# A change to a kernel

A Trainium2 kernel in raw Bass. Each change is traced through the code before it is run; then its result is given, and at the end why.

## The inputs

From the reference program:

~~~python
kernel_name = 'mk_xattn_ffn_d1_seqx_r2_3bbf11'
~~~

The reference program's inputs, by name, type and shape:

~~~text
x: float32 [8, 512, 512]
ctx_1024: float32 [8, 512, 512]
mask_BxS2_bf1: bool [8, 512]
L0_xattn_Wq: float32 [512, 512]
L0_xattn_bq: float32 [512]
L0_xattn_Wk: float32 [512, 512]
L0_xattn_bk: float32 [512]
L0_xattn_Wv: float32 [512, 512]
L0_xattn_bv: float32 [512]
L0_xattn_Wo: float32 [512, 512]
L0_xattn_bo: float32 [512]
L0_ffn_Ws: float32 [512, 8]
L0_ffn_bs: float32 [8]
L0_ffn_W1: float32 [8, 512, 2048]
L0_ffn_b1: float32 [8, 2048]
L0_ffn_W2: float32 [8, 2048, 512]
L0_ffn_b2: float32 [8, 512]
~~~

## The kernel

This version passes the check below. Parts that the changes do not touch are left out, as marked.

~~~python
import itertools
from contextlib import ExitStack
import concourse.bass as bass
from concourse import mybir
F32 = mybir.dt.float32
F32R = mybir.dt.float32r
BF16 = mybir.dt.bfloat16
F16 = mybir.dt.float16
I32 = mybir.dt.int32
U8 = mybir.dt.uint8
ALU = mybir.AluOpType
ACT = mybir.ActivationFunctionType
AX = mybir.AxisListType
P = 128
QUAD = 32
BANK = 512
MASKED = 2.0 ** 100
B, S, D = 8, 512, 512
H, DH = 16, 32
E, F = 8, 2048
N = B * S
# ... lines 22 to 25 left out
NT = N // P
HG = P // DH
GB = H // HG
NG = B * GB
NGEN = 8
# ... lines 31 to 47 left out
    def wait_ge(self, sem, value):
        if self.passed.get(id(sem), 0) < value:
            self.engine.wait_ge(sem, value)
            self.passed[id(sem)] = value
# ... lines 52 to 55 left out
        self.after, self.line = after, line
# ... lines 57 to 61 left out
        self.parts = {}
        self.lines = {}
    def add(self, engine, step, at, after=(), line=None, takes=None, frees=None, cost=None):
        line = (engine, line or step[0])
        part = Part(engine, step, at + LAG.get(line, 0), cost or COST[engine][step[0]], after, line, takes, frees)
# ... lines 67 to 142 left out
        self.steps = []
# ... lines 144 to 358 left out
def attention_agenda():
# ... lines 360 to 365 left out
    slots = [("wo", c) for c in range(DC)]
# ... lines 367 to 402 left out
        i, before = g - 2, (g - 2) % GB
# ... lines 404 to 517 left out
def attention_moe_kernel(nc, x, ctx_T, mask, Wq, bq, Wk, bk, Wv, bv, Wo, bo,
# ... lines 519 to 526 left out
    with ExitStack() as top:
        def sem(name):
            return top.enter_context(nc.semaphore(name))
        def sb(scope, name, shape, dt=F32):
            return scope.enter_context(nc.sbuf_tensor(name, shape, dt))
        ps_gen = [top.enter_context(nc.psum_tensor(f"ps_gen{i}", [P, BANK], F32)) for i in range(NGEN)]
        ident = sb(top, "ident", [P, P])
        probs = sb(top, "probs", [P, NT, E])
# ... lines 535 to 556 left out
        bs_b = sb(p1, "bs_b", [P, E])
# ... lines 558 to 575 left out
        max_rows = [by_row[n * QUAD:n * QUAD + HG * TB, :] for n in range(2)]
        p1.close()
        FB = 2 * P
        NPIECE = F // FB
        NF = F // P
        TT = K // P
        PIECES = E * NPIECE
# ... lines 583 to 591 stand in the diff
        w2_raw = [sb(p3, f"w2_raw{i}", [P, 2, D]) for i in range(NR)]
        w1s = [[sb(p3, f"w1_{k}{i}", [P, DC, FB], F32R) for k in ("hi", "lo")] for i in range(NR)]
        w2s = [[sb(p3, f"w2_{k}{i}", [P, 2, D], F32R) for k in ("hi", "lo")] for i in range(NR)]
        b1_cols = sb(p3, "b1_cols", [P, P])
        ones_h = sb(p3, "ones_h", [P, P], BF16)
        tri = sb(p3, "tri", [P, P], BF16)
        after = sb(p3, "after", [P, P], BF16)
# ... lines 599 to 608 stand in the diff
        b2_b = [sb(p3, f"b2_b{i}", [P, D]) for i in range(2)]
        gel_tail = [[sb(p3, f"gel_tail_{k}{i}", [P, K], F32R) for k in ("hi", "lo")] for i in range(2)]
        b2_scaled = [sb(p3, f"b2_scaled{i}", [P, D]) for i in range(TT)]
# ... lines 612 to 614 left out
        blk = [sb(p3, f"blk{i}", [P, B_N, P]) for i in range(2)]
        idx = sb(p3, "idx", [P, E, TT], I32)
        idx_part = sb(p3, "idx_part", [P, E, B_N], I32)
        prob_of = sb(p3, "prob_of", [P, 2 * TT, E])
        turned = [sb(p3, f"turned{i}", [P, DC, P]) for i in range(2)]
        thr = sb(p3, "thr", [P, E], I32)
        cand = sb(p3, "cand", [P, 24], I32)
        cnt = sb(p3, "cnt", [P, 24])
        okc = sb(p3, "okc", [P, 24])
        ind = sb(p3, "ind", [P, 576], BF16)
        marks = sb(p3, "marks", [P, E, 2, NT], BF16)
        totals = sb(p3, "totals", [P, 3 * P], BF16)
        ranked = sb(p3, "ranked", [P, 6, 2, NT])
        slot_i = sb(p3, "slot_i", [P, E, NT], I32)
        low_i = sb(p3, "low_i", [P, E, NT], I32)
        high_i = sb(p3, "high_i", [P, E, NT], I32)
        low_h = sb(p3, "low_h", [P, E, NT], F16)
        high_h = sb(p3, "high_h", [P, E, NT], F16)
        hot_a = sb(p3, "hot_a", [P, NT * 2 * A_N], F16)
# ... lines 634 to 638 left out
        ps_den, ps_first = ps_gen[NGEN - 2], ps_gen[NGEN - 1]
# ... lines 640 to 674 left out
        s_tables, s_offsets, s_sel = sem("s_tables"), sem("s_offsets"), sem("s_sel")
        s_asked, s_counted = sem("s_asked"), sem("s_counted")
        s_marked, s_totalled, s_totals, s_ranked = sem("s_marked"), sem("s_totalled"), sem("s_totals"), sem("s_ranked")
# ... lines 678 to 693 left out
        def full(*key):
            i, _, fill = agenda.bank[key]
            return s_full[i], fill + 1
        def drained(*key):
            i, use, _ = agenda.bank[key]
            return s_drained[i], use + 1
        def free(*key):
            i, use, _ = agenda.bank[key]
# ... lines 702 to 740 left out
        def hnT_of(n):
            return hnT if n < NT - TB else v_sb[:, n - (NT - TB), :].rearrange("p (c t) -> p c t", c=DC)
        def wide_rt(t):
            return t[:, :].rearrange("p (t a) -> p t a", a=1).to_broadcast([P, TB, E])
# ... lines 745 to 747 left out
        def pick(w, part, h):
            return qst[2][:, 2 * "kq".index(w) + part, h * P:(h + 1) * P]
# ... lines 750 to 758 left out
        def kept(w, g, part):
            return qk_rows["qk".index(w), g % 2, part]
        def kept_rows(w, g, part):
            return kept(w, g, part).rearrange("(h d) s -> d h s", d=DH)
        x1_stored = [(s_x1_store[i], 16 * agenda.residuals[i]) for i in range(NX)]
        hn_stored = [(s_hn_store[i], 16 * agenda.residuals[i]) for i in range(NX)] + [(s_probs_store, 16 * B)]
        projections_done = [full("proj", "q", NG - 1), full("proj", "k", NG - 1), full("v", B - 1, TB - 1)]
# ... lines 766 to 776 stand in the diff
            return TT + ex * (TT + NQ)
        def turned_of(ex, r):
            if ex == 0:
# ... lines 780 to 794 left out
        order = [(ex, j) for ex in range(E) for j in range(NF)]
# ... lines 796 to 799 left out
        def three(psum, pairs, e):
            n = len(pairs)
            for i, ((wh, wl), (mh, ml)) in enumerate(pairs):
                e.matmul(psum, lhsT=wh, rhs=mh, start=(i == 0), stop=False)
                e.matmul(psum, lhsT=wh, rhs=ml, start=False, stop=False)
                last = e.matmul(psum, lhsT=wl, rhs=mh, start=False, stop=(i == n - 1))
            return last
        def sync_program(e):
# ... lines 808 to 817 left out
            def load_b2(ex):
# ... lines 819 to 821 left out
                e.dma_start(b2_b[k][:, :], b2[ex:ex + 1, :].to_broadcast([P, D])).then_inc(s_b2[k], 16)
            for kind, *at in agenda.order["sync"]:
                if kind == "first":
                    what, t = at
                    src = (x_tok if what == "x" else ctx_T[0])[t * P:(t + 1) * P, :]
                    e.dma_start(tile_in(what, 0, t), src).then_inc(s_first_in[what][t], 16)
                elif kind == "small":
                    e.dma_start(ws_sb[:, :, 0:E], Ws.rearrange("(c p) n -> p c n", p=P)).then_inc(s_small_in, 16)
                    e.dma_start(bs_b[:, :], bs.rearrange("(a n) -> a n", a=1).to_broadcast([P, E])).then_inc(s_small_in, 16)
                    e.dma_start(bo_b[:, :], bo.rearrange("(a n) -> a n", a=1).to_broadcast([P, D])).then_inc(s_small_in, 16)
# ... lines 832 to 858 left out
                elif kind == "mask_row":
# ... lines 860 to 865 left out
                    src = raw(mask_rows[b:b + 1, :]).rearrange("p (a n) -> p a n", a=1).to_broadcast([1, HG, S])
                    e.dma_start(raw(kst[k][ROW_MASK:ROW_MASK + 1, :, :]), src).then_inc(s_mask_row[k], 16)
# ... lines 868 to 916 left out
                elif kind == "choice_out":
# ... lines 918 to 920 left out
                    e.dma_start(dst, probs[:, b * TB:(b + 1) * TB, :]).then_inc(s_probs_store, 16)
            on.wait_ge(s_asked, 1)
# ... lines 923 to 929 left out
        def gpsimd_program(e):
# ... lines 931 to 936 left out
            def slot_free(key):
# ... lines 938 to 948 left out
                else:
                    on.wait_ge(*full("route", *at))
                    on.wait_ge(s_hn_store[residual_slot(*at)], 16 * agenda.residual_no[tuple(at)])
            e.memset(ident[:, :], 0.0).then_inc(s_ident, 1)
            on.wait_ge(s_ident, 1)
            e.affine_select(out=ident[:, :], in_=ident[:, :], compare_op=ALU.not_equal, fill=1.0, base=0,
                            pattern=[[-1, P]], channel_multiplier=1).then_inc(s_ident, 1)
            e.memset(half[:, :], -0.5).then_inc(s_ident, 1)
            for kind, *at in agenda.order["pool"]:
# ... lines 958 to 980 left out
                elif kind == "small":
                    on.wait_ge(s_ones_rows[0], 2)
                    e.memset(ws_sb[:, :, E:QUAD], 0.0).then_inc(s_ws0, 1)
                elif kind == "load":
# ... lines 985 to 987 left out
                    src = (x_tok if what == "x" else ctx_T.rearrange("b d s -> (b d) s"))[(b * TB + t) * P:(b * TB + t + 1) * P, :]
                    e.dma_start(tile_in(what, b, t), src).then_inc(s_x_in[agenda.slot[key]], 16)
# ... lines 990 to 1007 left out
                elif kind == "recip":
# ... lines 1009 to 1013 left out
                    e.tensor_copy(rden_wide[:, :, :].rearrange("p t (h d) -> p t h d", d=DH),
                                  rden[:, :].rearrange("p (h t d) -> p t h d", t=TB, d=1).to_broadcast([P, TB, HG, DH])
# ... lines 1016 to 1024 left out
                elif kind == "tables":
                    for s, value in projections_done:
                        on.wait_ge(s, value)
                    n = 0
                    def made(instruction):
                        nonlocal n
# ... lines 1031 to 1040 stand in the diff
                    made(e.memset(ones_h[:, :], 1.0))
                    made(e.affine_select(out=tri[:, :], in_=ones_h[:, :], compare_op=ALU.is_ge, fill=0.0,
                                         base=0, pattern=[[1, P]], channel_multiplier=-1))
                    made(e.memset(after[:, :], 0.0))
                    for n4 in range(4):
                        c = slice(n4 * NT, (n4 + 1) * NT)
                        made(e.affine_select(out=after[c, c], in_=ones_h[c, c], compare_op=ALU.is_gt, fill=0.0,
                                             base=0, pattern=[[1, NT]], channel_multiplier=-1))
                    for n2 in range(2):
                        made(e.memset(after[2 * n2 * NT:(2 * n2 + 1) * NT, (2 * n2 + 1) * NT:(2 * n2 + 2) * NT], 1.0))
                    assert n == TABLES
            def gather(ex):
# ... lines 1053 to 1059 left out
                else:
                    if ex >= 3:
                        on.wait_ge(s_tr, TT * (ex - 1))
                    for n in range(B_N):
# ... lines 1064 to 1074 left out
            for ex in range(E):
# ... lines 1076 to 1090 left out
                if ex == E - 2:
                    for tt in range(TT):
                        on.wait_ge(s_idx, idx_done(E - 1))
                        on.wait_ge(s_y, TT * (E - 1))
                        for other in range(TT):
                            on.wait_ge(s_add[other], 16 * (E - 1))
                        e.indirect_dma_start(y_sb[tt][:, :], None, out_tok,
                                             bass.IndirectOffsetOnAxis(ap=idx[:, E - 1, tt:tt + 1], axis=0)).then_inc(s_sum_in[tt], 16)
            for tt in range(TT):
                on.wait_ge(s_add[tt], 16 * E)
        def scalar_program(e):
            on = Waiter(e)
            for kind, *at in agenda.order["act"]:
# ... lines 1104 to 1125 left out
                elif kind == "proj" and at[2] == DC - 1:
                    w, g, _ = at
# ... lines 1128 to 1147 left out
                elif kind == "sum":
                    g, h, t = at
                    c = slice(h * TB + t, h * TB + t + 1)
                    psum = ps("max", g, h, t)
# ... lines 1152 to 1201 left out
            def rows_hi(ex, tt):
                r = ex * TT + tt
                on.wait_ge(s_tr, r + 1)
                if ex >= 2:
                    on.wait_ge(s_up, NF * (ex - 1))
                e.activation(hT[ex % 2][0][:, :, tt * P:(tt + 1) * P], turned_of(ex, r), ACT.Copy).then_inc(s_hT_hi, 1)
# ... lines 1208 to 1218 left out
            for tt in range(TT):
                rows_hi(0, tt)
            gelu(0)
            for i, (ex, j) in enumerate(order):
# ... lines 1223 to 1229 left out
                if j == NF - 1 and ex < E - 1:
                    on.wait_ge(*prob_landed(ex))
                    for tt in range(TT):
                        on.wait_ge(s_yb, TT * ex + tt + 1)
# ... lines 1234 to 1241 stand in the diff
                turn, i = agenda.ln_turn[key], stat_slot(key)
                e.bn_stats(stat[i][:, :], src).then_inc(s_ln, 1)
                on.wait_ge(s_ln, 3 * turn + 1)
# ... lines 1245 to 1251 left out
            for kind, *at in agenda.order["dve"]:
# ... lines 1253 to 1259 left out
                elif kind == "turn_lo":
                    b, t = at
                    hi, lo = xT
                    cols = slice(t * P, (t + 1) * P)
# ... lines 1264 to 1271 left out
                elif kind == "tables":
                    on.wait_ge(s_tables, TABLES)
# ... lines 1274 to 1292 left out
                elif kind == "bias":
# ... lines 1294 to 1298 left out
                    e.tensor_tensor(bias_q[:, :, :], bias_cols[:, 0:DC].rearrange("p (b c) -> p b c", b=1).to_broadcast([P, B, DC]),
                                    keep[:, :].rearrange("p (b c) -> p b c", c=1).to_broadcast([P, B, DC]), ALU.mult).then_inc(s_any, 1)
# ... lines 1301 to 1397 left out
                elif kind == "x1_norm":
# ... lines 1399 to 1403 left out
                    else:
                        if t < TB - 2:
                            on.wait_ge(s_av, NPAIR * NG)
                        else:
                            on.wait_ge(*full("back", b - 1, TB - 1))
                            on.wait_ge(s_x1, NT)
                        on.wait_ge(s_x1_kept, t + 1)
                        normalise(("x1", b, t), ps("out", b, t)[:, :], drained_sem("out", b, t), hn_tile(b, t))
                elif kind == "back":
# ... lines 1413 to 1415 left out
                    parts = ps("back", b, t)[:, 0:P].rearrange("p (c w) -> p w c", w=QUAD)[:, 0:E, :]
                    e.reduce_sum(probs[:, n, :], parts, AX.X).then_inc(drained_sem("back", b, t), 1)
                    on.wait_ge(*drained("back", b, t))
                    e.tensor_tensor(probs[:, n, :], probs[:, n, :], bs_b[:, :], ALU.add).then_inc(s_lg, 1)
# ... lines 1420 to 1426 left out
                elif kind == "choice":
                    b, = at
                    v = probs[:, b * TB:(b + 1) * TB, :]
# ... lines 1430 to 1435 left out
            n_sel = 0
            def mark():
                nonlocal n_sel
                n_sel += 1
                return s_sel, 1
            def start_search():
                e.memset(thr[:, :], 0).then_inc(*mark())
            def ask(group, k):
                ne, nc_ = len(group), 1 << BITS[group]
                if k == 0:
                    e.memset(cnt[:, :], float(K)).then_inc(*mark())
                cand_v = cand[:, 0:ne * nc_].rearrange("p (e j) -> p e j", j=nc_)
                ind_v = ind[:, 0:NT * ne * (nc_ - 1)].rearrange("p (t e j) -> p t e j", e=ne, j=nc_ - 1)
                on.wait_ge(s_offsets, 2)
                on.wait_ge(s_sel, n_sel)
                e.tensor_tensor(cand_v, offsets[group][:, k:k + 1, :].to_broadcast([P, ne, nc_]),
# ... lines 1452 to 1461 stand in the diff
                    e.tensor_tensor(ind[:, 0:NT // 2 * n], ind[:, 0:NT // 2 * n], ind[:, NT // 2 * n:NT * n], ALU.add).then_inc(*mark())
                    on.wait_ge(s_sel, n_sel)
                    e.tensor_tensor(ind[:, 0:NT // 4 * n], ind[:, 0:NT // 4 * n], ind[:, NT // 4 * n:NT // 2 * n], ALU.add).then_inc(s_asked, 1)
            def answer(group, k):
                ne, nc_ = len(group), 1 << BITS[group]
# ... lines 1467 to 1473 stand in the diff
                e.scalar_tensor_tensor(okc_v, cnt_v, float(K), cand_v.bitcast(F32), ALU.is_ge, ALU.mult).then_inc(*mark())
                on.wait_ge(s_sel, n_sel)
                e.reduce_max(thr[:, group[0]:group[0] + ne].bitcast(F32), okc_v, AX.X).then_inc(*mark())
            def mark_chosen(group):
                ne, e0 = len(group), group[0]
                wide_thr = thr[:, e0:e0 + ne].bitcast(F32).rearrange("p (e a) -> p e a", a=1).to_broadcast([P, ne, NT])
                mine = probs[:, :, e0:e0 + ne].rearrange("p t e -> p e t")
                on.wait_ge(s_sel, n_sel)
# ... lines 1482 to 1495 stand in the diff
                on.wait_ge(s_sel, n_sel)
                e.tensor_single_scalar(low_i[:, c, :], slot_i[:, c, :], A_N - 1, ALU.bitwise_and).then_inc(*mark())
                t_low = n_sel
                e.tensor_single_scalar(high_i[:, c, :], slot_i[:, c, :], 5, ALU.arith_shift_right).then_inc(*mark())
                t_high = n_sel
                on.wait_ge(s_sel, t_low)
                e.tensor_copy(low_h[:, c, :], low_i[:, c, :]).then_inc(*mark())
                on.wait_ge(s_sel, t_high)
                e.tensor_copy(high_h[:, c, :], high_i[:, c, :]).then_inc(*mark())
            def hot_view(tile, ne, width):
                return tile[:, 0:NT * ne * width].rearrange("p (t e a) -> p t e a", e=ne, a=width)
            def hot_low(exps):
                ne, e0 = len(exps), exps[0]
                on.wait_ge(s_listed, listed_before(exps))
                on.wait_ge(s_sel, n_sel)
                e.tensor_tensor(hot_view(hot_a, ne, A_N),
                                low_h[:, e0:e0 + ne, :].rearrange("p e (t a) -> p t e a", a=1).to_broadcast([P, NT, ne, A_N]),
                                dig_a[:, :].rearrange("p (t e a) -> p t e a", t=1, e=1).to_broadcast([P, NT, ne, A_N]),
                                ALU.is_equal).then_inc(*mark())
# ... lines 1515 to 1520 stand in the diff
                                ALU.is_equal).then_inc(*mark())
                on.wait_ge(s_sel, n_sel)
                e.tensor_tensor(hot_view(hot_b, ne, B_N), hot_view(hot_b, ne, B_N),
                                tok[:, :].rearrange("p (t e a) -> p t e a", e=1, a=1).to_broadcast([P, NT, ne, B_N]),
                                ALU.mult).then_inc(s_hot, 1)
            def write_idx(exps):
# ... lines 1527 to 1536 stand in the diff
                if round_at(i - 1) is not None:
                    answer(REST, round_at(i - 1))
                if round_at(i) is not None:
                    ask(REST, round_at(i))
                if i == MARK_AT:
                    mark_chosen(REST)
                if i == MARK_AT + 1:
                    keep_totals(REST)
                if i == MARK_AT + 2:
# ... lines 1546 to 1559 stand in the diff
                answer(FIRST, k)
            mark_chosen(FIRST)
            keep_totals(FIRST)
            slots(FIRST)
# ... lines 1564 to 1569 stand in the diff
                on.wait_ge(s_blk[ex % 2], 16 * B_N * ((ex + 1) // 2))
                on.wait_ge(s_hT_lo, r - 1)
                e.transpose(turned[r % 2][:, :, :].rearrange("p c (a i) -> p a c i", i=QUAD),
                            blk[ex % 2][:, n * tt:n * (tt + 1), :].rearrange("p a (c d) -> p a c d", d=QUAD)).then_inc(s_tr, 1)
            def rows_lo(ex, tt):
                r = ex * TT + tt
                cols = slice(tt * P, (tt + 1) * P)
                on.wait_ge(s_hT_hi, r + 1)
                if ex >= 2:
                    on.wait_ge(s_up, NF * (ex - 1))
                hi, lo = hT[ex % 2]
                e.tensor_tensor(lo[:, :, cols], turned_of(ex, r), raw(hi[:, :, cols]), ALU.subtract).then_inc(s_hT_lo, 1)
# ... lines 1582 to 1602 left out
                e.tensor_tensor(w1s[n][1][:, :, :], w1_raw[n][:, :, :], raw(w1s[n][0][:, :, :]), ALU.subtract).then_inc(s_split_early, 1)
            def early_w2_lo(n):
                on.wait_ge(s_split_act, 2 * n + 2)
                e.tensor_tensor(w2s[n][1][:, :, :], w2_raw[n][:, :, :], raw(w2s[n][0][:, :, :]), ALU.subtract).then_inc(s_split_early, 1)
# ... lines 1607 to 1621 stand in the diff
                        on.wait_ge(*prob_landed(ex))
                        on.wait_ge(s_sum_b2, tt + 1)
                        on.wait_ge(s_add[tt], 16 * ex)
                        e.scalar_tensor_tensor(y_out[tt][:, :], ps_y[tt], prob(ex, tt), b2_scaled[tt][:, :],
                                               ALU.mult, ALU.add).then_inc(s_yb, 1)
                elif j == NF - 1:
                    on.wait_ge(s_b2[ex % 2], 16 * (ex // 2 + 1))
                    for tt in range(TT):
                        if tt < TT - 1:
                            on.wait_ge(s_y_full, (TT - 1) * ex + tt + 1)
                        else:
                            on.wait_ge(s_down, NF * (ex + 1))
# ... lines 1634 to 1637 left out
                if BODY - TT <= i < BODY:
                    tt = i - (BODY - TT)
                    on.wait_ge(s_b2_scaled, tt + 1)
                    on.wait_ge(s_sum_in[tt], 16)
# ... lines 1642 to 1651 stand in the diff
            for kind, *at in agenda.order["pe"]:
                if kind == "turn":
                    b, t = at
                    psum, tile = ps("turn", b, t), tile_in("x", b, t)
                    on.wait_ge(*free("turn", b, t))
                    on.wait_ge(s_norm_x, b * TB + t + 1)
                    for c in range(DC):
                        last = e.transpose(psum[:, c * P:(c + 1) * P], tile[:, c * P:(c + 1) * P], ident[:, :])
                    last.then_inc(full_sem("turn", b, t), 1)
# ... lines 1661 to 1668 left out
                elif kind == "v":
                    b, t = at
                    cols = slice(t * P, (t + 1) * P)
# ... lines 1672 to 1677 left out
                elif kind == "proj":
# ... lines 1679 to 1681 left out
                    psum = ps("proj", w, g)[:, :]
                    src = xT if w == "q" else cT
# ... lines 1684 to 1696 left out
                    last = e.matmul(psum, lhsT=wl, rhs=src[0][:, i, :], start=False, stop=(i == DC - 1))
                    if i == DC - 1:
                        last.then_inc(full_sem("proj", w, g), 1)
# ... lines 1700 to 1727 left out
                elif kind == "rden":
# ... lines 1729 to 1731 left out
                    for t in range(TB):
                        last = e.transpose(ps("rden", g)[:, t * P:(t + 1) * P], rden_wide[:, t, :], ident[:, :])
                    last.then_inc(full_sem("rden", g), 1)
# ... lines 1735 to 1741 left out
                elif kind == "att":
# ... lines 1743 to 1749 left out
                    for kt, h in itertools.product(tiles, range(HG)):
                        last = e.matmul(ps("att", g)[h * DH:(h + 1) * DH, :], lhsT=v_sb[:, kt, (c4 * HG + h) * DH:(c4 * HG + h + 1) * DH],
                                        rhs=p_ring[((g * KT + kt) * HG + h) % NP_][:, :], start=(kt == 0), stop=(kt == KT - 1))
                    last.then_inc(s_av, 1)
                elif kind in ("outa", "osum", "out"):
# ... lines 1755 to 1763 left out
                    for c in range(first, stop):
# ... lines 1765 to 1767 left out
                        last = e.matmul(ps(*key)[:, :], lhsT=ol, rhs=w_hi["o"][:, c, :], start=False, stop=(c in (GB // 2 - 1, GB - 1)))
# ... lines 1769 to 1771 left out
                    else:
                        last.then_inc(full_sem(*key), 1)
                elif kind == "route":
# ... lines 1775 to 1778 left out
                    for c in range(DC):
                        last = e.transpose(ps("route", b, t)[:, c * P:(c + 1) * P], tile[:, c * P:(c + 1) * P], ident[:, :])
                    last.then_inc(full_sem("route", b, t), 1)
                elif kind == "logits":
# ... lines 1783 to 1788 left out
                    for c in range(DC):
                        last = e.matmul(ps("logits", b, t)[c * QUAD:(c + 1) * QUAD, 0:P], lhsT=ws_sb[:, c, :], rhs=own[:, c, :],
                                        start=True, stop=True)
                    last.then_inc(full_sem("logits", b, t), 1)
# ... lines 1793 to 1797 left out
            def count(group, k):
                ne, nc_ = len(group), 1 << BITS[group]
                part = NT // 4 * ne * (nc_ - 1)
# ... lines 1801 to 1830 stand in the diff
                a = hot_a[:, 0:NT * ne * A_N].rearrange("p (t m) -> p t m", t=NT)
                b = hot_b[:, 0:NT * ne * B_N].rearrange("p (t m) -> p t m", t=NT)
                on.wait_ge(s_hot, listed_before(exps) + 1)
# ... lines 1834 to 1840 stand in the diff
                    count(REST, round_at(i - 1))
                if i == MARK_AT + 1:
# ... lines 1843 to 1852 stand in the diff
                    keep_busy(4)
            total(FIRST)
# ... lines 1855 to 1861 stand in the diff
                    on.wait_ge(s_hT_lo, tt - 1)
                on.wait_ge(s_rows[tt], 16)
                for c in range(DC):
                    last = e.transpose(ps_tr[tt % 2][:, c * P:(c + 1) * P], rows[tt][:, c * P:(c + 1) * P], ident[:, :])
                last.then_inc(s_tr, 1)
            def up(m):
                ex, j = divmod(m, NF)
                n = m // 2
                w = w1s[n % NR]
                col = slice((j % 2) * P, (j % 2 + 1) * P)
# ... lines 1872 to 1878 left out
            def down_tile(m, tt):
                ex, j = divmod(m, NF)
# ... lines 1881 to 1883 left out
                c = slice(tt * P, (tt + 1) * P)
# ... lines 1885 to 1891 left out
            def down(m):
                ex, j = divmod(m, NF)
                for tt in range(TT):
                    last = down_tile(m, tt)
                    if j == NF - 1 and tt < TT - 1:
                        last.then_inc(s_y_full, 1)
                last.then_inc(s_down, 1)
            def up_half(m, n2, high):
                w = w1s[0]
                col = slice(m * P, (m + 1) * P)
                toks = slice(n2 * (K // 2), (n2 + 1) * (K // 2))
                psum = ps_up[m][:, toks]
                if high:
                    on.wait_ge(s_hT_hi, 2 * n2 + 2)
                    on.wait_ge(s_split_act, 1)
                    for c in range(DC):
                        e.matmul(psum, lhsT=w[0][:, c, col], rhs=hT[0][0][:, c, toks], start=(c == 0), stop=False)
                    return
                on.wait_ge(s_hT_lo, 2 * n2 + 2)
                for c in range(DC):
                    e.matmul(psum, lhsT=w[0][:, c, col], rhs=hT[0][1][:, c, toks], start=False, stop=False)
                on.wait_ge(*w1_split(0))
                for c in range(DC):
                    last = e.matmul(psum, lhsT=w[1][:, c, col], rhs=hT[0][0][:, c, toks], start=False, stop=(c == DC - 1))
                if n2 == 1:
# ... lines 1917 to 1922 stand in the diff
            turn_rows(3)
            up_half(1, 0, True)
            up_half(0, 0, False)
            up_half(1, 0, False)
# ... lines 1927 to 1945 stand in the diff
                sync_program(e)
            @block.gpsimd
            def _(e):
                gpsimd_program(e)
            @block.scalar
            def _(e):
                scalar_program(e)
            @block.vector
            def _(e):
                vector_program(e)
            @block.tensor
            def _(e):
# ... lines 1958 to 1961 left out
def kernel(**inputs):
# ... lines 1963 to 1967 left out
    for name in _INS:
# ... lines 1969 to 1978 left out
        args.append(nc.dram_tensor(f"in_{name}", a.shape, mybir.dt.from_np(a.dtype), kind="ExternalInput").ap())
# ... lines 1980 to 1984 left out
    mask_rows = nc.dram_tensor("mask_rows", inputs['mask_BxS2_bf1'].shape, F32R, kind="Internal").ap()
# ... lines 1986 to 1989 left out
~~~

## The check

Each version is built for the chip and then run in the instruction-level simulator with its race detector on. The run must end, and the outputs must be finite and agree with the reference within bounds. A version can fail by a data race, a semaphore race, a deadlock, NaN or inf, wrong values, a read of memory that it has not written, or a refusal by the build. The simulator fills memory that was never written with NaN and refuses most reads of bytes that still belong to an earlier tile.

## Change 1, to the kernel above

~~~diff
--- before.py
+++ after.py
@@ -583,9 +583,12 @@
         NR = 3
         A_N, B_N = QUAD, K // QUAD
         TOK0 = N // 2
-        FIRST, REST = (0, 1), tuple(range(2, E))
-        BITS = {FIRST: 3, REST: 2}
-        SHIFTS = {g: list(range(30 - BITS[g], -1, -BITS[g])) for g in (FIRST, REST)}
+        FIRST, SECOND, REST = (0,), (1,), tuple(range(2, E))
+        BITS = {FIRST: 4, SECOND: 4, REST: 2}
+        SHIFTS = {g: list(range(30 - BITS[g], -1, -BITS[g])) for g in (FIRST, SECOND, REST)}
+        for g in (FIRST, SECOND):
+            SHIFTS[g].append(0)
+        MARKS = 2 * NT
         p3 = ExitStack()
         sb(p3, "pad3", [P, 32])
         w1_raw = [sb(p3, f"w1_raw{i}", [P, DC, FB]) for i in range(NR)]
@@ -599,10 +602,12 @@
         tok = sb(p3, "tok", [P, NT], F16)
         dig_a = sb(p3, "dig_a", [P, A_N], F16)
         dig_b = sb(p3, "dig_b", [P, B_N], F16)
-        count_of = sb(p3, "count_of", [P, 8], I32)
+        count_of = sb(p3, "count_of", [P, 16], I32)
         shift_of = {g: sb(p3, f"shift_of{len(g)}", [P, len(SHIFTS[g])], I32) for g in (FIRST, REST)}
+        shift_of[SECOND] = shift_of[FIRST]
         sb(p3, "pad4", [P, 96])
         offsets = {g: sb(p3, f"offsets{len(g)}", [P, len(SHIFTS[g]), 1 << BITS[g]], I32) for g in (FIRST, REST)}
+        offsets[SECOND] = offsets[FIRST]
         hT = [[sb(p3, f"hT_{k}{i}", [P, DC, K], F32R) for k in ("hi", "lo")] for i in range(2)]
         gel = [sb(p3, f"gel{i}", [P, K]) for i in range(2)]
         gel_s = [[sb(p3, f"gel_{k}{i}", [P, K], F32R) for k in ("hi", "lo")] for i in range(2)]
@@ -766,11 +771,23 @@
         def round_at(i):
             return i - 2 if 2 <= i < 2 + len(SHIFTS[REST]) else None
         MARK_AT = 2 + len(SHIFTS[REST])
-        HOT_AT = {0: (1,), MARK_AT + 3: (2, 3), MARK_AT + 7: (4, 5), MARK_AT + 11: (6, 7)}
+        HOT_AT = {MARK_AT + 3: (2, 3), MARK_AT + 7: (4, 5), MARK_AT + 11: (6, 7)}
         def rounds_before(group):
-            return 0 if group == FIRST else len(SHIFTS[FIRST])
-        def pairs_of(group):
-            return [(e0, e0 + 1) for e0 in group[::2]]
+            return sum(len(SHIFTS[g]) for g in (FIRST, SECOND, REST)[:(FIRST, SECOND, REST).index(group)])
+        def asked_before(group):
+            return {FIRST: 0, SECOND: 2 * rounds_before(SECOND), REST: 2 * rounds_before(REST)}[group]
+        def nth(group):
+            return (FIRST, SECOND, REST).index(group) + 1
+        def units_of(group):
+            return [group] if len(group) == 1 else [(e0, e0 + 1) for e0 in group[::2]]
+        def columns(group, n):
+            w = MARKS * len(units_of(group)[0])
+            return slice(n * w, (n + 1) * w)
+        def search_bank(group):
+            return ps_first if group == SECOND else ps_den
+        def count_bank(group, k):
+            return ps_gen[5] if group == SECOND and k < BEFORE else search_bank(group)
+        BEFORE = 3
         def listed_before(exps):
             return {0: 0, 1: 1, 2: 2, 4: 3, 6: 4}[exps[0]]
         def idx_done(ex):
@@ -1031,10 +1048,11 @@
                         n += 1
                         instruction.then_inc(s_tables, 1)
                         on.wait_ge(s_tables, n)
-                    made(e.iota(count_of[:, :], pattern=[[1, 8]], base=0, channel_multiplier=0))
-                    for group in (FIRST, REST):
-                        made(e.iota(shift_of[group][:, :], pattern=[[-BITS[group], len(SHIFTS[group])]], base=SHIFTS[group][0],
-                                    channel_multiplier=0))
+                    made(e.iota(count_of[:, :], pattern=[[1, 16]], base=0, channel_multiplier=0))
+                    made(e.iota(shift_of[REST][:, :], pattern=[[-BITS[REST], len(SHIFTS[REST])]], base=SHIFTS[REST][0], channel_multiplier=0))
+                    steps = len(SHIFTS[FIRST]) - 1
+                    made(e.iota(shift_of[FIRST][:, 0:steps], pattern=[[-BITS[FIRST], steps]], base=SHIFTS[FIRST][0], channel_multiplier=0))
+                    made(e.memset(shift_of[FIRST][:, steps:steps + 1], SHIFTS[FIRST][steps]))
                     made(e.iota(tok[:, :], pattern=[[P, NT]], base=-TOK0, channel_multiplier=1, allow_small_or_imprecise_dtypes=True))
                     made(e.iota(dig_a[:, :], pattern=[[1, A_N]], base=0, channel_multiplier=0, allow_small_or_imprecise_dtypes=True))
                     made(e.iota(dig_b[:, :], pattern=[[1, B_N]], base=0, channel_multiplier=0, allow_small_or_imprecise_dtypes=True))
@@ -1234,8 +1252,8 @@
                         if ex > 0:
                             on.wait_ge(s_add[tt], 16 * ex)
                         e.activation(y_out[tt][:, :], y_sb[tt][:, :], ACT.Copy, scale=prob(ex, tt)).then_inc(s_y, 1)
-                if ex + 1 < E and NF - 6 <= j < NF - 2:
-                    rows_hi(ex + 1, j - (NF - 6))
+                if ex + 1 < E and NF - 5 <= j < NF - 1:
+                    rows_hi(ex + 1, j - (NF - 5))
         def vector_program(e):
             on = Waiter(e)
             def statistics(key, src):
@@ -1452,10 +1470,13 @@
                                 thr[:, group[0]:group[0] + ne].rearrange("p (e a) -> p e a", a=1).to_broadcast([P, ne, nc_]),
                                 ALU.bitwise_or).then_inc(*mark())
                 on.wait_ge(s_sel, n_sel)
-                e.tensor_tensor(ind_v, probs[:, :, group[0]:group[0] + ne].rearrange("p t (e a) -> p t e a", a=1)
-                                .to_broadcast([P, NT, ne, nc_ - 1]),
-                                cand_v.bitcast(F32)[:, :, 1:nc_].rearrange("p (a e) j -> p a e j", a=1)
-                                .to_broadcast([P, NT, ne, nc_ - 1]), ALU.is_ge).then_inc(*(mark() if group == REST else (s_asked, 1)))
+                halves = 1 if group == REST else 2
+                for n in range(halves):
+                    ts = slice(n * NT // halves, (n + 1) * NT // halves)
+                    size = [P, NT // halves, ne, nc_ - 1]
+                    e.tensor_tensor(ind_v[:, ts, :, :], probs[:, ts, group[0]:group[0] + ne].rearrange("p t (e a) -> p t e a", a=1).to_broadcast(size),
+                                    cand_v.bitcast(F32)[:, :, 1:nc_].rearrange("p (a e) j -> p a e j", a=1).to_broadcast(size), ALU.is_ge
+                                    ).then_inc(*(mark() if group == REST else (s_asked, 1)))
                 if group == REST:
                     n = ne * (nc_ - 1)
                     on.wait_ge(s_sel, n_sel)
@@ -1467,7 +1488,7 @@
                 cand_v = cand[:, 0:ne * nc_].rearrange("p (e j) -> p e j", j=nc_)
                 cnt_v = cnt[:, 0:ne * nc_].rearrange("p (e j) -> p e j", j=nc_)
                 okc_v = okc[:, 0:ne * nc_].rearrange("p (e j) -> p e j", j=nc_)
-                part = ps_den[:, 0:NT // 4 * ne * (nc_ - 1)].rearrange("p (t e j) -> p e j t", e=ne, j=nc_ - 1)
+                part = count_bank(group, k)[:, 0:NT // 4 * ne * (nc_ - 1)].rearrange("p (t e j) -> p e j t", e=ne, j=nc_ - 1)
                 on.wait_ge(s_counted, rounds_before(group) + k + 1)
                 e.reduce_sum(cnt_v[:, :, 1:nc_], part, AX.X).then_inc(*mark())
                 on.wait_ge(s_sel, n_sel)
@@ -1482,14 +1503,15 @@
                 e.tensor_tensor(marks[:, e0:e0 + ne, 0, :], mine, wide_thr, ALU.is_gt).then_inc(*mark())
                 e.tensor_tensor(marks[:, e0:e0 + ne, 1, :], mine, wide_thr, ALU.is_equal).then_inc(s_marked, 1)
             def keep_totals(group):
-                n = len(pairs_of(group)) * P
-                on.wait_ge(s_totalled, 1 if group == FIRST else 2)
-                e.tensor_copy(totals[:, 0:n], ps_first[:, 0:n] if group == FIRST else ps_den[:, 0:n]).then_inc(s_totals, 1)
+                n = len(units_of(group)) * P
+                rows_ = MARKS * len(units_of(group)[0])
+                on.wait_ge(s_totalled, nth(group))
+                e.tensor_copy(totals[0:rows_, 0:n], (ps_den if group == REST else ps_first)[0:rows_, 0:n]).then_inc(s_totals, 1)
             def slots(group):
                 ne, e0 = len(group), group[0]
                 c = slice(e0, e0 + ne)
-                rank = ps_den[:, 0:ne * 2 * NT].rearrange("p (e m t) -> p e m t", m=2, t=NT)
-                on.wait_ge(s_ranked, 1 if group == FIRST else 2)
+                rank = search_bank(group)[:, 0:ne * 2 * NT].rearrange("p (e m t) -> p e m t", m=2, t=NT)
+                on.wait_ge(s_ranked, nth(group))
                 e.tensor_tensor(ranked[:, 0:ne, :, :], rank, marks[:, c, :, :], ALU.mult).then_inc(*mark())
                 on.wait_ge(s_sel, n_sel)
                 e.scalar_tensor_tensor(slot_i[:, c, :], ranked[:, 0:ne, 0, :], -1.0, ranked[:, 0:ne, 1, :], ALU.add, ALU.add).then_inc(*mark())
@@ -1515,6 +1537,7 @@
             def hot_high(exps):
                 ne, e0 = len(exps), exps[0]
                 on.wait_ge(s_listed, listed_before(exps))
+                on.wait_ge(s_sel, n_sel)
                 e.tensor_tensor(hot_view(hot_b, ne, B_N),
                                 high_h[:, e0:e0 + ne, :].rearrange("p e (t a) -> p t e a", a=1).to_broadcast([P, NT, ne, B_N]),
                                 dig_b[:, :].rearrange("p (t e a) -> p t e a", t=1, e=1).to_broadcast([P, NT, ne, B_N]),
@@ -1527,10 +1550,10 @@
                 on.wait_ge(s_listed, listed_before(exps) + 1)
                 for n, ex in enumerate(exps):
                     for r in range(P // QUAD):
-                        src = ps_den[n * A_N:(n + 1) * A_N, n * B_N + r:(n + 1) * B_N:P // QUAD]
+                        src = search_bank(exps)[n * A_N:(n + 1) * A_N, n * B_N + r:(n + 1) * B_N:P // QUAD]
                         e.tensor_scalar(idx[r * QUAD:(r + 1) * QUAD, ex, :], src, float(TOK0), None, ALU.add).then_inc(s_idx, 1)
                     for q in range(NQ if ex > 0 else 0):
-                        src = ps_den[n * A_N:(n + 1) * A_N, n * B_N:(n + 1) * B_N]
+                        src = search_bank(exps)[n * A_N:(n + 1) * A_N, n * B_N:(n + 1) * B_N]
                         e.tensor_scalar(idx_part[q * QUAD:(q + 1) * QUAD, ex, :], src, float(NQ), float(NQ * TOK0 + q), ALU.mult, ALU.add
                                         ).then_inc(s_idx, 1)
             def route_beside(i):
@@ -1546,14 +1569,30 @@
                     slots(REST)
                 if i in HOT_AT:
                     hot_low(HOT_AT[i])
-                    if i == 0:
-                        hot_high(HOT_AT[i])
-                if i > 0 and i - 1 in HOT_AT and i > 1:
+                if i - 1 in HOT_AT:
                     hot_high(HOT_AT[i - 1])
+                if i - 2 in HOT_AT:
+                    write_idx(HOT_AT[i - 2])
+            def second_before(i):
+                if i in (1, 2):
+                    answer(SECOND, BEFORE + 2 * i)
                 if i == 1:
-                    write_idx(HOT_AT[0])
-                if i > 2 and i - 2 in HOT_AT:
-                    write_idx(HOT_AT[i - 2])
+                    ask(SECOND, BEFORE + 3)
+                if i == 2:
+                    mark_chosen(SECOND)
+                if i == 3:
+                    slots(SECOND)
+                    hot_low((1,))
+                if i == 4:
+                    write_idx((1,))
+            def second_behind(i):
+                if i in (0, 1):
+                    answer(SECOND, BEFORE + 2 * i + 1)
+                    ask(SECOND, BEFORE + 2 * i + 2)
+                if i == 2:
+                    keep_totals(SECOND)
+                if i == 3:
+                    hot_high((1,))
             start_search()
             for k in range(len(SHIFTS[FIRST])):
                 ask(FIRST, k)
@@ -1564,6 +1603,10 @@
             hot_low((0,))
             hot_high((0,))
             write_idx((0,))
+            ask(SECOND, 0)
+            for k in range(2):
+                answer(SECOND, k)
+                ask(SECOND, k + 1)
             def turn_blocks(ex, tt):
                 r = ex * TT + tt
                 n = P // QUAD
@@ -1607,15 +1650,21 @@
             rows_lo(0, 0)
             rows_lo(0, 1)
             early_w1_lo(0)
+            answer(SECOND, 2)
+            ask(SECOND, 3)
             rows_lo(0, 2)
             rows_lo(0, 3)
             early_w2_lo(0)
+            answer(SECOND, 3)
+            ask(SECOND, 4)
             early_w1_lo(1)
             early_w2_lo(1)
             gelu_lo(0)
             for i, (ex, j) in enumerate(order):
+                second_before(i)
                 if i + 1 < len(order):
                     gelu_lo(i + 1)
+                second_behind(i)
                 if i == len(order) - 1:
                     for tt in range(TT):
                         on.wait_ge(s_tail, tt + 1)
@@ -1642,10 +1691,10 @@
                     e.tensor_tensor(b2_scaled[tt][:, :], b2_scaled[tt][:, :], y_sb[tt][:, :], ALU.add).then_inc(s_sum_b2, 1)
                 if j % 2 == 1 and i // 2 + EARLY < PIECES:
                     split_piece(i // 2 + EARLY)
-                if ex + 1 < E and NF - 7 <= j < NF - 3:
-                    turn_blocks(ex + 1, j - (NF - 7))
                 if ex + 1 < E and NF - 6 <= j < NF - 2:
-                    rows_lo(ex + 1, j - (NF - 6))
+                    turn_blocks(ex + 1, j - (NF - 6))
+                if ex + 1 < E and NF - 5 <= j < NF - 1:
+                    rows_lo(ex + 1, j - (NF - 5))
         def tensor_program(e):
             on = Waiter(e)
             on.wait_ge(s_ident, 2)
@@ -1801,30 +1850,32 @@
                 for i in range(NGEN):
                     on.wait_ge(s_drained[i], agenda.bank_uses[i])
                 on.wait_ge(s_tables, TABLES)
-                on.wait_ge(s_asked, rounds_before(group) + k + 1)
                 parts = 1 if group == REST else 4
                 for n in range(parts):
-                    last = e.matmul(ps_den[:, 0:part], lhsT=ones_h[:, :], rhs=ind[:, n * part:(n + 1) * part], start=(n == 0), stop=(n == parts - 1))
+                    on.wait_ge(s_asked, asked_before(group) + (k + 1 if group == REST else 2 * k + 1 + n // 2))
+                    last = e.matmul(count_bank(group, k)[:, 0:part], lhsT=ones_h[:, :], rhs=ind[:, n * part:(n + 1) * part], start=(n == 0), stop=(n == parts - 1))
                 last.then_inc(s_counted, 1)
             def keep_busy(n, psum=ps_gen[2]):
                 on.wait_ge(s_drained[2], agenda.bank_uses[2])
                 on.wait_ge(s_split_act, 1)
                 for _ in range(n):
                     e.matmul(psum[:, :], lhsT=w1s[0][0][:, 0, 0:P], rhs=w1s[0][0][:, 0:2, :], start=True, stop=True)
-            def pair_marks(e0):
-                return marks[:, e0:e0 + 2, :, :].rearrange("p e m t -> p (e m t)")
+            def marks_of(unit):
+                return marks[:, unit[0]:unit[0] + len(unit), :, :].rearrange("p e m t -> p (e m t)")
             def total(group):
-                psum = ps_first if group == FIRST else ps_den
-                on.wait_ge(s_marked, 1 if group == FIRST else 2)
-                for n, (e0, _) in enumerate(pairs_of(group)):
-                    last = e.matmul(psum[:, n * P:(n + 1) * P], lhsT=pair_marks(e0), rhs=ones_h[:, :], start=True, stop=True)
+                psum = ps_den if group == REST else ps_first
+                on.wait_ge(s_marked, nth(group))
+                for n, unit in enumerate(units_of(group)):
+                    last = e.matmul(psum[0:MARKS * len(unit), n * P:(n + 1) * P], lhsT=marks_of(unit), rhs=ones_h[:, :], start=True, stop=True)
                 last.then_inc(s_totalled, 1)
             def rank_all(group):
-                on.wait_ge(s_totals, 1 if group == FIRST else 2)
-                for n, (e0, _) in enumerate(pairs_of(group)):
-                    c = slice(n * P, (n + 1) * P)
-                    e.matmul(ps_den[:, c], lhsT=tri[:, :], rhs=pair_marks(e0), start=True, stop=False)
-                    last = e.matmul(ps_den[:, c], lhsT=totals[:, c], rhs=after[:, :], start=False, stop=True)
+                on.wait_ge(s_totals, nth(group))
+                psum = search_bank(group)
+                for n, unit in enumerate(units_of(group)):
+                    w = MARKS * len(unit)
+                    c = columns(group, n)
+                    e.matmul(psum[:, c], lhsT=tri[:, :], rhs=marks_of(unit), start=True, stop=False)
+                    last = e.matmul(psum[:, c], lhsT=totals[0:w, n * P:(n + 1) * P], rhs=after[0:w, 0:w], start=False, stop=True)
                 last.then_inc(s_ranked, 1)
             def list_slots(exps):
                 ne = len(exps)
@@ -1834,7 +1885,7 @@
                 if exps == (1,):
                     on.wait_ge(s_hT_lo, TT)
                 for t in range(NT):
-                    last = e.matmul(ps_den[0:ne * A_N, 0:ne * B_N], lhsT=a[:, t, :], rhs=b[:, t, :], start=(t == 0), stop=(t == NT - 1))
+                    last = e.matmul(search_bank(exps)[0:ne * A_N, 0:ne * B_N], lhsT=a[:, t, :], rhs=b[:, t, :], start=(t == 0), stop=(t == NT - 1))
                 last.then_inc(s_listed, 1)
             def route_beside(i):
                 if round_at(i - 1) is not None:
@@ -1843,10 +1894,20 @@
                     total(REST)
                 if i == MARK_AT + 2:
                     rank_all(REST)
-                if i == 1:
-                    list_slots(HOT_AT[0])
-                if i > 2 and i - 2 in HOT_AT:
+                if i - 2 in HOT_AT:
                     list_slots(HOT_AT[i - 2])
+            def second_before(i):
+                if i in (0, 1):
+                    count(SECOND, BEFORE + 2 * i + 1)
+                if i == 2:
+                    total(SECOND)
+            def second_behind(i):
+                if i in (0, 1):
+                    count(SECOND, BEFORE + 2 * i + 2)
+                if i == 2:
+                    rank_all(SECOND)
+                if i == 3:
+                    list_slots((1,))
             for k in range(len(SHIFTS[FIRST])):
                 count(FIRST, k)
                 if k > 1:
@@ -1855,7 +1916,11 @@
             rank_all(FIRST)
             keep_busy(12)
             list_slots((0,))
-            keep_busy(12)
+            keep_busy(2)
+            count(SECOND, 0)
+            keep_busy(4)
+            count(SECOND, 1)
+            keep_busy(4)
             def turn_rows(tt):
                 on.wait_ge(s_idx, idx_done(0))
                 if tt >= 2:
@@ -1917,6 +1982,8 @@
                     last.then_inc(s_up, 1)
             for tt in range(3):
                 turn_rows(tt)
+                if tt == 2:
+                    count(SECOND, 2)
                 if tt < 2:
                     keep_busy(2, ps_up[1])
             up_half(0, 0, True)
@@ -1927,19 +1994,22 @@
             for m in range(2):
                 up_half(m, 1, True)
                 up_half(m, 1, False)
+            count(SECOND, 3)
             up(2)
             for i, (ex, j) in enumerate(order[:BODY]):
                 if i > 1:
                     up(i + 1)
                 route_beside(i)
+                second_before(i)
                 down(i)
+                second_behind(i)
             for m in range(BODY + 1, len(order)):
                 up(m)
             for tt in range(TT):
                 for m in range(BODY, len(order)):
                     last = down_tile(m, tt)
                 last.then_inc(s_tail, 1)
-        TABLES = 15
+        TABLES = 16
         with nc.Block() as block:
             @block.sync
             def _(e):
~~~

### Trace

1. The hunks, in order.
   - Constants: FIRST=(0,), SECOND=(1,), REST=2..7; BITS 4/4/2; a trailing shift 0; MARKS=64.
   - `count_of` grows to 16; `shift_of` and `offsets` of SECOND alias FIRST's.
   - Helpers `asked_before`, `nth`, `units_of`, `columns`, `search_bank`, `count_bank`; HOT_AT loses key 0.
   - Pool tables: one more `made`; TABLES 16.
   - `rows_hi`, `turn_blocks` and `rows_lo` move one j later.
   - `ask` writes `ind` in halves, each raising `s_asked`.
   - `answer`, `keep_totals`, `slots` and `write_idx` choose a bank; `hot_high` gains a wait.
   - Vector and PE gain `second_before`/`second_behind` and early SECOND rounds; `count`, `total`, `rank_all` and `list_slots` follow.

2. Shapes. NT=32, NF=16; `turn_rows(3)` as the last call makes TT=4, K=512, B_N=16. FIRST shifts are 26,22,18,14,10,6,2 plus 0: 8 rounds. REST has 28..0 by 2: 15. `ind` uses 32·1·15=480 of 576; `cand`, `cnt` and `okc` use 16 of 24. A count part is 8·15=120 columns, four of them 480. REST uses 576 and 24 as before. All fit.

3. Does the repeated shift 0 damage the search? Bits 2 and 3 are settled by shift 2. The last round forms `thr | j`, j=0..15. Candidates that add bit 2 or 3 are larger prefixes that already failed, so their count is below K. The maximum passing candidate is still thr plus the best of 0..3; duplicates do no harm. The j=0 column of `cnt` holds K from the k==0 memset. Values stay correct.

4. Tables. 1 (`count_of`) + 1 (REST) + 1 (FIRST iota) + 1 (memset) + 3 (tok, dig_a, dig_b) + 1 ones + 1 tri + 1 after + 4 selects + 2 memsets = 16, matching TABLES. The iota covers 0:7, the memset 7:8, so every byte of `shift_of` is written. The lines forming `offsets` are left out; `on.wait_ge(s_offsets, 2)` fits two writes, FIRST and REST. Names are `shift_of1`/`shift_of6`, with no clash.

5. Space. `count_of` +32 B, `shift_of` −8, `offsets` 512 against 320: +216 B per partition. Later p3 tensors shift over p1's released bytes; p1's map is left out, so no overlap can be shown or excluded.

6. `s_asked`. FIRST and SECOND raise it twice a round. PE waits `asked_before + 2k+1+n//2`: parts 0,1 (columns 0..239) need the first half, t=0..15, which is 240 columns; parts 2,3 need the second. SECOND k=0 waits 17 and 18, k=7 waits 31 and 32. REST starts at 2·16=32, waiting 33..47. Both increments come from VectorE, a strict FIFO in the Trainium skill's TensorE page. Sync's `wait_ge(s_asked, 1)` now passes after half an ask; earlier vector work still precedes it and the second half reads only `probs` and `cand`. No count disagrees.

7. Round order on vector: asks 0,1,2 after `write_idx((0,))`; answer 2/ask 3, answer 3/ask 4 among the early splits. i=0 behind: answer 4, ask 5. i=1 before: answer 5, ask 6; behind: answer 6, ask 7. i=2 before: answer 7, mark; behind: totals. i=3: slots, hot_low, then hot_high. i=4: write_idx. PE: counts 0,1, then 2 after `turn_rows(2)`, 3 before `up(2)`, 4/5 around down(0), 6/7 around down(1), total/rank around down(2), list after down(3). Each answer waits 8+k+1. All eight rounds pair.

8. Does PE and vector waiting close a cycle?
   - `turn_rows(2)` needs early `rows_lo`; `rows_lo(0,0)` and `rows_lo(0,1)` precede answer 2.
   - `up_half(0,0,False)` needs `early_w1_lo(0)`, also before answer 2.
   - count 3 follows `up_half(m,1,False)`, needing `s_hT_lo` 4; `rows_lo(0,3)` precedes answer 3.
   - i=0: count 5 needs ask 5, behind gelu_lo(1) and answer 4; `ps_up[1]` was finished and count 4 precedes down(0).
   - i=1: ask 7 sits behind gelu_lo(2), whose up(2) is already issued.
   - i=2: rank needs totals behind gelu_lo(3); up(3) is issued at PE i=2 before `second_before`.
   - i=3: hot_high is behind gelu_lo(4); up(4) comes first.
   No cycle in the printed lines.

9. Can REST's round 0 disturb SECOND's buffers? `ask(REST, 0)` belongs to `route_beside(2)`. Vector's `second_before(2)` opens the trip, so answer 7 has waited `s_counted` 16 and PE no longer reads `ind`. `cnt` is reset after `mark_chosen` waited on `s_sel`. PE's `count(REST, 0)` at i=3 goes to `ps_den`, while SECOND's rank and list use `ps_first`. Separate banks.

10. Banks. SECOND rounds 0..2 use `ps_gen[5]`, later ones `ps_first`. The assignment of `ps_up`, `ps_y` and `ps_tr` is left out. If `ps_tr` holds `ps_first`, count 3 comes after `s_hT_lo` 4, so all its readers are done. If `ps_gen[5]` is a `ps_y` bank, answer 2 precedes ask 3, count 3 and so down(0). Were it `ps_up[1]`, `keep_busy(2, ps_up[1])` could meet answer 1's read; no printed line says so. Within `ps_first`: total follows answer 7 through `s_marked`, rank follows the copy through `s_totals`, the list follows slots' read through `s_hot`, and write_idx is last.

11. Ranks. A single unit gives out [64,128] from `marks_of` [128,64]; `totals[0:64]` is copied from exactly those rows, so no unwritten PSUM is read. The second matmul contracts 64 rows with `after[0:64,0:64]`, which holds both diagonals and the 0:32×32:64 ones block. Output columns 0:64 match `slots`' (e m t). REST keeps w=128, three units. `nth` gives 1,2,3 for each of `s_marked`, `s_totalled`, `s_totals` and `s_ranked`.

12. Hot lists: `s_listed` thresholds 1, then 2 for (2,3) at i=20. `hot_high((1,))` waits for `s_listed` 1 and all `s_sel`, so `high_h` is complete. `write_idx((1,))` at i=4 is well before `turn_blocks(1,0)` at j=10, and Pool's idx wait still counts the same increments.

13. The shift by one j. `turn_blocks` at j=10..13, `rows_hi` and `rows_lo` at 11..14. `turn_blocks` tt=2 at j=12 needs `s_hT_lo` r−1, met by `rows_lo` tt=0 at j=11. up of the next expert is issued at PE i=15; `rows_lo` tt=3 at vector j=14 depends on up(15), issued at PE i=14. Closed.

14. The printed lines show no fault. The riskiest access is the SECOND counts in `ps_gen[5]` and `ps_first`, closed by the chain from answer 2 through ask 3 to count 3, with `s_hT_lo` 4 before count 3. The hidden bank assignment and the shifted p3 addresses are the remaining doubt. Forecast: it passes.

Verdict before the run: it passes the check (chance of passing: 75 in 100).

### Result

The version passed the check.

## Why change 1 passed

A near version failed with a data race:

~~~text
RaceCondition: Single-core race (core 0)
READ(high_h) without proper synchronization with prior op WRITE(high_h) which is DVE instruction #1452, but this READ is only synchronized with DVE instructions through #1450.
Prior Instruction I-9177 : DVE TensorCopy wait:S[s_sel]>=85 out=[dt.float16@high_h_set+32:[[256, 128], [1, 32]]] in=[dt.int32@high_i_set+32:[[256, 128], [1, 32]]]  update:S[s_sel]++1
Current Instruction I-9178 : DVE TensorTensor out=[dt.float16@hot_b_set:[[1024, 128], [1, 512]]] in=[dt.float16@high_h_set+32:[[256, 128], [1, 32], [0, 16]], dt.float16@dig_b_set:[[16, 128], [0, 32], [1, 16]]] op=AluOpType.is_equal  update:S[s_sel]++1
~~~

From that version to this one:

~~~diff
--- before.py
+++ after.py
@@ -1538,4 +1538,5 @@
                 ne, e0 = len(exps), exps[0]
                 on.wait_ge(s_listed, listed_before(exps))
+                on.wait_ge(s_sel, n_sel)
                 e.tensor_tensor(hot_view(hot_b, ne, B_N),
                                 high_h[:, e0:e0 + ne, :].rearrange("p e (t a) -> p t e a", a=1).to_broadcast([P, NT, ne, B_N]),
@@ -1582,5 +1583,5 @@
                 if i == 3:
                     slots(SECOND)
-                    hot_high((1,))
+                    hot_low((1,))
                 if i == 4:
                     write_idx((1,))
@@ -1592,5 +1593,5 @@
                     keep_totals(SECOND)
                 if i == 3:
-                    hot_low((1,))
+                    hot_high((1,))
             start_search()
             for k in range(len(SHIFTS[FIRST])):
~~~

The easiest break is `high_h` at trip 3. `slots(SECOND)` ends with `e.tensor_copy(high_h[:, c, :], high_i[:, c, :])`, which raises `s_sel`, and `hot_high((1,))` reads `high_h`.

In the near version `hot_high((1,))` came straight after `slots(SECOND)` and waited only on `s_listed`. The message names that pair: the copy, DVE #1452, waits for `s_sel` 85, the `high_i` increment. The reading TensorTensor carries no `s_sel` wait, so it is synchronized only through #1450. The copies into `low_h` and `high_h` then make 86 and 87, which nothing awaited before that read.

Here `hot_low((1,))` comes first, and its `on.wait_ge(s_sel, n_sel)` asks for 87, which covers `high_h`. The added `on.wait_ge(s_sel, n_sel)` in `hot_high` then asks for 88, `hot_low`'s own increment. By the code, either edit orders `high_h`, but only the new order also puts `hot_low`'s write of `hot_a` before the `s_hot` increment that `list_slots` waits for. Neither was run alone.

The rule comes from the message: program order on VectorE does not order a read after a write. The Trainium skill's VectorE page agrees that DRAIN does not make a same-engine read-after-write safe. In the earlier kernel `hot_low` always preceded `hot_high` and carried the wait.

The trace in hindsight. The forecast was right. Step 12 decided it: it closes the `high_h` read by `hot_high((1,))` with the `s_sel` wait, the exact place where the near version raced. Recounted: 16 tables, 8 and 15 rounds, waits 17 to 32 and 33 to 47, +216 B. Step 14 ranked the bank use as riskiest, while the near run shows `high_h` was the live one. Steps 4, 5, 8 and 10 rested partly on left-out lines (`offsets` writes, p1's map, waits inside `gelu_lo` and `down_tile`, assignments of `ps_up`, `ps_y`, `ps_tr`). The pass settles the doubts on banks, deadlock and the shifted addresses for the simulator, not for the chip.

To carry over. When a VectorE routine is moved or called in a new order, check that it waits for the last increment of each tile it reads; a predecessor that carried the wait may no longer stand between them.
